# A change to a kernel

A Trainium2 kernel in raw Bass. Each change is traced through the code before it is run; then its result is given, and at the end why.

## The inputs

From the reference program:

~~~python
kernel_name = 'mk_gps_d1_gnn_r8_bff6d9'
~~~

The reference program's inputs, by name, type and shape:

~~~text
x: float32 [384, 1024]
src: int32 [12288]
dst: int32 [12288]
edge_type_5: int32 [12288]
L0_gnn_edge_type_weights: float32 [4]
L0_gnn_wq: float32 [1024, 1024]
L0_gnn_bq: float32 [1024]
L0_gnn_wk: float32 [1024, 1024]
L0_gnn_bk: float32 [1024]
L0_gnn_wv: float32 [1024, 1024]
L0_gnn_bv: float32 [1024]
L0_gnn_wiq: float32 [1024, 1024]
L0_gnn_biq: float32 [1024]
L0_gnn_wik: float32 [1024, 1024]
L0_gnn_bik: float32 [1024]
L0_gnn_wiv: float32 [1024, 1024]
L0_gnn_biv: float32 [1024]
L0_gnn_wo: float32 [1024, 1024]
L0_gnn_bo: float32 [1024]
L0_mix_Wq: float32 [1024, 1024]
L0_mix_bq: float32 [1024]
L0_mix_Wk: float32 [1024, 1024]
L0_mix_bk: float32 [1024]
L0_mix_Wv: float32 [1024, 1024]
L0_mix_bv: float32 [1024]
L0_mix_Wo: float32 [1024, 1024]
L0_mix_bo: float32 [1024]
L0_ffn_base_W: float32 [1024, 1024]
L0_ffn_base_b: float32 [1024]
L0_ffn_disc_mu: float32 [8, 1024]
L0_ffn_disc_sigma: float32 [8, 1024]
L0_ffn_down_W: float32 [8, 1024, 64]
L0_ffn_down_b: float32 [8, 64]
L0_ffn_up_W: float32 [8, 64, 1024]
L0_ffn_up_b: float32 [8, 1024]
L0_ffn_conv_W: float32 [8, 1024, 1024]
L0_ffn_conv_b: float32 [8, 1024]
~~~

## The kernel

This version passes the check below. Parts that the changes do not touch are left out, as marked.

~~~python
from contextlib import ExitStack
import concourse.bass as bass
from concourse import mybir
F32 = mybir.dt.float32
F32R = mybir.dt.float32r
I32 = mybir.dt.int32
U32 = mybir.dt.uint32
ALU = mybir.AluOpType
ACT = mybir.ActivationFunctionType
X = mybir.AxisListType.X
ds = bass.ds
P = 128
N = 384
D = 1024
NT = N // P
KB = D // P
HD = 64
HALF = 512
E = 12288
CH = E // P
CJ = 3
STEPS = CH // CJ
STREAMS = 4
SP_ROWS = P // 2
DEEP = CH // STREAMS
QUARTERS = (1, 2, 3, 0)
DEAD = 262144.0
EXPERTS = 8
R = 64
EPS = 1e-5
SCALE = 1.0 / HD ** 0.5
ABSENT = -1e30
FAINTEST = 1e-30
SLOTS = 3
WARM = 21
FILL = 4
FIRST = 32
QUAD = 32
NQ = P // QUAD
JOBS = 40
SPARE = 4
A_SLOTS = (0, 1, 2, SLOTS + SPARE - 1)
A_USES = [(A_SLOTS[a % 4], a // 4) for a in range(FIRST)]
A_BANKS = (0, 1, 6, 7)
DEPTH = len(A_SLOTS) - 1
def adds(j):
    return j - j // GROUP
def slot_use(r):
    return r % SLOTS, FIRST // 4 + r // SLOTS
V2_JOBS = ((0, 1, 2, 3), (5, 6, 7, 8))
K2_FIRST = 4
GROUP = 4
SHARE = HD // GROUP
def pair_jobs(j):
    first = 9 + 4 * j
    if j == KB - 1:
        return None, first + 1, first, first + 2
    return first, first + 1, first + 2, first + 3
TAIL = [slot_use(JOBS + b) for b in range(23)]
SPARE_FIRST = (0, 0, 0, FIRST // 4)
C_USES = TAIL[:16]
E_USES = [(SLOTS + n, SPARE_FIRST[n]) for n in range(SPARE)] + TAIL[16:20]
V_USES = [(SLOTS + n, SPARE_FIRST[n] + 1) for n in range(SPARE)] + TAIL[20:23] + [(SLOTS, 2)]
BIAS_ROW = 96
def score_bank(h, t):
    return 1 if h and t == NT - 1 else 2 + 3 * h + t
V2_BANKS = ((2, 3, 4), (5, 6, 7))
C_ORDER = (((1, 0), (1, 1), (0, 0), (0, 1), (0, 2), (1, 2), (1, 3), (0, 3)),
           ((1, 0), (1, 1), (1, 2), (1, 3), (0, 0), (0, 1), (0, 2), (0, 3)))
C_BANKS = ((3, 4, 6), (0, 5, 2))
E_BANKS = ((3, 2, 6), (0, 4, 5))
V_BANKS = (1, 7)
LN_BANKS = ((6, 4, 2), (6, 4, 0))
C_ID, C_TRI, C_ONES, C_EIDX, C_ONE, C_ALL = 0, 128, 256, 384, 392, 520
def gps_layer(nc, x, out, weights, conv, down, upT, up_b, down_b, conv_b, disc, bias_cols,
              rows, edge_weights, edge_rows, edge_cols, consts):
    with ExitStack() as ctx:
        def sb(name, shape, dt):
            return ctx.enter_context(nc.sbuf_tensor(name, shape, dt))
        def sem(name):
            return ctx.enter_context(nc.semaphore(name))
        key_dram = nc.dram_tensor("key_dram", [CH, P], F32, kind="Internal").ap()
        turn_dram = [nc.dram_tensor(f"turn{h}", [P, NT * N], F32, kind="Internal").ap() for h in range(2)]
        tables = [nc.dram_tensor(f"table{g}", [N * N, 1], F32, kind="Internal").ap() for g in range(STREAMS)]
# ... lines 85 to 91 left out
        Q2 = sb("Q2", [P, KB, N], F32)
        V2 = sb("V2", [P, KB, N], F32)
        mask = sb("mask", [P, NT, N], F32)
        U = sb("U", [P, 6 * D], F32)
        x_rows = U[:, 0:NT * D].rearrange("p (t d) -> p t d", t=NT)
# ... lines 97 to 128 left out
        def raw_value(j):
            return v2_rows[:, :, j * P:(j + 1) * P] if j else mix_v.rearrange(rows_of_three, t=NT)
        ecol = v2f[:, 1536:1536 + 3 * CH]
        ekey = v2f[:, 1824:1824 + CH]
# ... lines 133 to 140 left out
        nmax = sb("nmax", [P, 2, NT], F32)
        ssum = sb("ssum", [P, 2, NT], F32)
        rsum = sb("rsum", [P, 2, NT], F32)
        tiny = sb("tiny", [P, 32], F32)
        PS = ctx.enter_context(nc.psum_tensor("PS", [P, 8, HALF], F32))
        raw += [V2[:].rearrange("p k n -> p (k n)")[:, n * D:(n + 1) * D] for n in range(3)]
        raw += [mask[:].rearrange("p t n -> p (t n)")[:, 0:D]]
        for part, k_tile, p_tile in ((w_hi, T1[0], probT[0]), (w_lo, T1[1], probT[1])):
            part += [k_tile[:].rearrange("p k n -> p (k n)")[:, n * D:(n + 1) * D] for n in range(3)]
            part += [p_tile[:].rearrange("p t n -> p (t n)")[:, 0:D]]
        row_bo = Q2[:].rearrange("p k n -> p (k n)")[:, 0:2 * D].rearrange("p (r d) -> p r d", r=2)
        k2f = U[:, NT * D:2 * NT * D]
        blank = Q2[:, 0:NT, :]
        nothing = Q2[:, NT:2 * NT, :]
        bias_rows = k2f[BIAS_ROW:BIAS_ROW + 2, 0:D]
        raw_down = k2f[:, D:D + KB * R].rearrange("p (k r) -> p k r", k=KB)
        raw_up = k2f[:, D + 512:D + 512 + KB * R].rearrange("p (k r) -> p k r", k=KB)
        raw_upb = k2f[:, 2 * D:2 * D + KB]
        raw_downb = k2f[:, 2 * D + 8:2 * D + 9]
        h_low = k2f[:, 2 * D + 16:2 * D + 16 + N]
        h_sum = k2f[:, 2 * D + 400:2 * D + 400 + N]
        xn_T = V2[:]
        sq_junk = k2f[:, 2 * D + 16:2 * D + 16 + N]
        sq_junk_act = k2f[:, 2 * D + 400:2 * D + 400 + N]
        t0h = T0[0][:].rearrange("p k n -> p (k n)")
        t0l = T0[1][:].rearrange("p k n -> p (k n)")
        wd = t0h[:, 0:KB * P].rearrange("p (k m) -> p k m", k=KB)
        hT = [t0h[:, D:D + N], t0h[:, D + N:D + 2 * N]]
        aug = [t0l[:, c * D:(c + 1) * D].rearrange("p (k m) -> p k m", k=KB) for c in range(2)]
        pc = [T2[c][:].rearrange("p k n -> p (k n)")[:, 0:D] for c in range(2)]
        disc_in = sb("disc_in", [P, 2, EXPERTS, KB], F32)
        dterm = sb("dterm", [P, 5, EXPERTS, KB], F32)
        moments = sb("moments", [P, 4, KB], F32)
        loss = sb("loss", [P, 5, EXPERTS], F32)
        pick_i = sb("pick_i", [P, 1], I32)
        w_in = [sem(f"w_in{s}") for s in range(SLOTS + SPARE)]
        hi_ready = [sem(f"hi_ready{s}") for s in range(SLOTS + SPARE)]
        lo_ready = [sem(f"lo_ready{s}") for s in range(SLOTS + SPARE)]
        w_used = [sem(f"w_used{s}") for s in range(SLOTS + SPARE)]
        cst_in = sem("cst_in")
        const_in = sem("const_in")
        ew_in = sem("ew_in")
        edges_in = sem("edges_in")
# ... lines 184 to 260 left out
        loss_sum = sem("loss_sum")
        idx_ready = sem("idx_ready")
        small_in = sem("small_in")
        convb_in = sem("convb_in")
        down_hi = sem("down_hi")
        down_ready = sem("down_ready")
        aug_hi = sem("aug_hi")
        aug_ready = sem("aug_ready")
        aug_zero = sem("aug_zero")
        hdown_done = sem("hdown_done")
        hlow_ready = sem("hlow_ready")
        h_step = sem("h_step")
        hT_hi = sem("hT_hi")
        hT_ready = sem("hT_ready")
        pc_hi = sem("pc_hi")
        base_in = sem("base_in")
        pc_zero = sem("pc_zero")
        bias_hi = sem("bias_hi")
        bias_ready = sem("bias_ready")
        pc_ready = sem("pc_ready")
        y_done = sem("y_done")
        y_ready = sem("y_ready")
        stored = sem("stored")
        block = ctx.enter_context(nc.Block())
        @block.sync
        def _(sp):
            def load_weights(slot, use, src):
                sp.wait_ge(lo_ready[slot], use + 1)
                sp.dma_start(raw[slot][:], src).then_inc(w_in[slot], 16)
            for t in range(NT):
                sp.dma_start(x_rows[:, t, 0:HALF], x[t * P:(t + 1) * P, 0:HALF]).then_inc(x_in[t][0], 16)
            sp.wait_ge(x_in[1][0], 16)
            load_weights(*A_USES[0], weights[0])
            sp.wait_ge(x_in[2][0], 16)
            load_weights(*A_USES[1], weights[1])
            sp.dma_start(cst[:, C_TRI:C_ALL], consts[:, C_TRI:C_ALL]).then_inc(cst_in, 16)
            sp.dma_start(erow_i, edge_rows).then_inc(edges_in, 16)
            sp.dma_start(ecol_i, edge_cols).then_inc(edges_in, 16)
            sp.dma_start(bias[:], bias_cols).then_inc(const_in, 16)
            sp.dma_start(disc_in[:], disc).then_inc(const_in, 16)
            load_weights(*A_USES[2], weights[2])
            for a in range(3, FIRST + 2):
                if a < FIRST:
# ... lines 304 to 315 left out
            def blocks_out(j, h):
                sp.wait_ge(block_ready, j * 6 + 3 * h + 3)
                if j:
                    sp.wait_ge(turned_in[h], 64 * j)
                sp.dma_start(turn_dram[h], blocks).then_inc(block_out, 16)
            def turned_back(j, h):
                sp.wait_ge(block_out, 16 * (2 * j + h + 1))
                if h and j:
                    sp.wait_ge(pT_ready, 2 * j)
                for c in range(NQ):
                    sp.dma_start(landing[h][c * QUAD:(c + 1) * QUAD, :].rearrange("j (a y) -> j a y", a=NQ),
                                 turn_dram[h].rearrange("(a j) (c y) -> c j a y", a=NQ, c=NQ)[c]
                                 ).then_inc(turned_in[h], 16)
# ... lines 329 to 339 left out
                load_weights(*slot_use(n + 3), weights[35 + n])
            for b in range(5, 16):
                load_weights(*C_USES[b], weights[72 + b])
                if b == 7:
                    sp.wait_ge(ml_ready, KB)
                    sp.wait_ge(score_read, KB * 6 + 1)
                if 7 <= b < 11:
                    load_weights(*E_USES[(b - 7)], weights[72 + 16 + (b - 7)])
            for e in range(4, 8):
                load_weights(*E_USES[e], weights[72 + 16 + e])
            sp.wait_ge(x2_turned, NT)
            sp.dma_start(bias_rows[0:1, :], rows[2:3, :]).then_inc(base_in, 16)
            sp.wait_ge(idx_ready, 1)
            expert = sp.value_load(pick_i[0:1, 0:1], min_val=0, max_val=EXPERTS - 1)
            sp.dma_start(raw_down, down[ds(expert, 1)].rearrange("a p k r -> (a p) k r")).then_inc(small_in, 16)
            sp.dma_start(raw_up, upT[ds(expert, 1)].rearrange("a p k r -> (a p) k r")).then_inc(small_in, 16)
            sp.dma_start(raw_upb, up_b[ds(expert, 1)].rearrange("a p k -> (a p) k")).then_inc(small_in, 16)
            sp.dma_start(raw_downb[0:R, :], down_b[ds(expert, 1)].rearrange("a r o -> (a r) o")).then_inc(small_in, 16)
            sp.dma_start(bias_rows[1:2, :], conv_b[ds(expert, 1)]).then_inc(convb_in, 16)
            for b, (s, use) in enumerate(V_USES):
                load_weights(s, use, conv[ds(expert * 8 + b, 1)].rearrange("a p n -> (a p) n"))
            for half in range(2):
                c = slice(half * HALF, (half + 1) * HALF)
                for t in range(NT):
                    sp.wait_ge(y_ready, half * NT + t + 1)
                    mine = P if half * NT + t < 2 * NT - 1 else SP_ROWS
                    sp.dma_start(out[t * P:t * P + mine, c], x_rows[0:mine, t, c]).then_inc(stored, 16)
            sp.wait_ge(stored, 16 * (2 * NT + 1))
        @block.gpsimd
        def _(pool):
            def split_lo(slot, use):
                pool.wait_ge(hi_ready[slot], use + 1)
                pool.tensor_tensor(w_lo[slot][:], raw[slot][:], w_hi[slot][:].bitcast(F32),
                                   ALU.subtract).then_inc(lo_ready[slot], 1)
            pool.dma_start(ew[:], edge_weights.partition_broadcast(P)).then_inc(ew_in, 16)
            given = [(lo_ready[s], 1) for s in range(SLOTS + SPARE)] + [
                (w_used[s], 1) for s in range(SLOTS + SPARE)] + [
                (where_ready, 2), (score_read, 1),
                (mixv_ready, 1), (mix_ready, 1), (o_summed, 1)] + [(b, 1) for b in bank_free]
            for n, (s, k) in enumerate(given):
                pool.memset(tiny[:, n:n + 1], 0.0).then_inc(s, k)
            pool.memset(blank, ABSENT).then_inc(blanked, 1)
            pool.memset(nothing, 0.0).then_inc(blanked, 1)
            pool.wait_ge(blanked, 2)
            pool.wait_ge(w_in[A_USES[0][0]], 16)
            for g in QUARTERS:
                pool.dma_start(tables[g].rearrange("(t p n) o -> p t (n o)", t=NT, p=P),
                               nothing if g else blank).then_inc(scattered[g], 16)
            pool.wait_ge(key_calc, 1)
            pool.dma_start(key_dram, erow[:, 0:P]).then_inc(key_out, 16)
            pool.wait_ge(prep, 7)
            pool.wait_ge(scattered[0], 16)
            pool.dma_start(tables[0][::N + 1, :].rearrange("(t p) o -> p (t o)", p=P),
                           ew[:, 3:4].broadcast_to([P, NT]), allow_slow_non_contiguous=True).then_inc(scattered[0], 16)
            for k in range(CH):
                g = QUARTERS[k % STREAMS]
                pool.wait_ge(where_ready, k // CJ + 3)
                pool.wait_ge(scattered[g], 16 * (k // STREAMS + 1 + (g == 0)))
                pool.indirect_dma_start(
                    tables[g], bass.IndirectOffsetOnAxis(ap=where[:, k:k + 1], axis=0),
                    evalue[:, k:k + 1], None, bounds_check=N * N - 1,
                    oob_is_err=False).then_inc(scattered[g], 16)
            for g, into in [(1, later[0]), (2, later[1]), (3, later[2]), (0, mask[:])]:
                pool.wait_ge(scattered[g], 16 * (DEEP + 1 + (g == 0)))
# ... lines 404 to 407 left out
            def mix_lo(j):
                pool.wait_ge(mh_ready, j + 1)
                high, low = (T2[c][:, j, :].rearrange(rows_of_three, t=NT) for c in range(2))
                pool.tensor_tensor(low, raw_value(j), high.bitcast(F32),
                                   ALU.subtract).then_inc(ml_ready, 1)
            def out_lo(j):
                pool.wait_ge(oh_ready, j + 1)
                high, low = (T0[c][:, j, :].rearrange("p (t a i) -> p a t i", t=NT, a=NQ) for c in range(2))
                pool.tensor_tensor(low, attn_o.rearrange("p (a t i) -> p a t i", t=NT, a=NQ), high.bitcast(F32),
                                   ALU.subtract).then_inc(ol_ready, 1)
            def values(j):
                mine = v2_rows[:, :, j * P:(j + 1) * P].rearrange("p t (h d) -> p t h d", h=2)
                pool.wait_ge(v_copied, 2 * NT)
                if j:
                    pool.wait_ge(pv_done, 2 * j)
                pool.tensor_copy(vs[:, :, :, 0:HD], mine).then_inc(vh_ready, 1)
                pool.wait_ge(vh_ready, j + 1)
                pool.tensor_tensor(vs[:, :, :, HD:P], mine, vs[:, :, :, 0:HD].bitcast(F32),
                                   ALU.subtract).then_inc(vs_ready, 1)
# ... lines 427 to 441 left out
            pool.wait_ge(feat_ready, KB // GROUP)
            pool.dma_start(x_rows, x.rearrange("(t p) d -> p t d", p=P)).then_inc(xr_in, 16)
            for j in range(KB - GROUP, KB):
                mix_lo(j)
                pool.wait_ge(ml_ready, j + 1)
            out_lo(KB - 1)
            pool.wait_ge(ol_ready, KB)
            pool.wait_ge(w_used[C_USES[15][0]], C_USES[15][1] + 2)
            pool.memset(t0l[:, 0:2 * D].bitcast(F32), 0.0).then_inc(aug_zero, 1)
            pool.wait_ge(aug_zero, 1)
            pool.memset(hT[0][R:P, :].bitcast(F32), 0.0).then_inc(aug_zero, 1)
            pool.wait_ge(aug_zero, 2)
            pool.memset(hT[1][R:P, :].bitcast(F32), 0.0).then_inc(aug_zero, 1)
            pool.wait_ge(aug_zero, 3)
            pool.memset(hT[0][R:R + 1, :].bitcast(F32), 1.0).then_inc(aug_zero, 1)
            pool.wait_ge(aug_zero, 4)
            pool.memset(hT[0][BIAS_ROW:BIAS_ROW + 2, :].bitcast(F32), 1.0).then_inc(aug_zero, 1)
            pool.wait_ge(aug_zero, 5)
            for part in range(2):
                pool.memset(pc[part][BIAS_ROW:P, :].bitcast(F32), 0.0).then_inc(pc_zero, 1)
                pool.wait_ge(pc_zero, part + 1)
            split_lo(*E_USES[7])
        @block.scalar
        def _(act):
            def split_hi(slot, use):
                act.wait_ge(w_in[slot], use * 16 + 16)
                act.wait_ge(w_used[slot], use + 1)
                act.activation(w_hi[slot][:], raw[slot][:], ACT.Copy).then_inc(hi_ready[slot], 1)
            def guess_rstd(n):
                t = n % NT
                act.wait_ge(var_ready, t + 3)
                act.activation(rstd[:, 1, t:t + 1], rstd[:, 0, t:t + 1], ACT.Sqrt).then_inc(rstd_guess, 1)
            def norm_rows(which, done):
                guess_rstd(NT * which)
                guess_rstd(NT * which + 1)
                act.wait_ge(rstd_ready, 2)
                act.activation(xn_rows[:, 1, :], x_rows[:, 1, :], ACT.Identity, scale=rstd[:, 2, 1:2],
                               bias=rstd[:, 3, 1:2]).then_inc(done, 1)
                guess_rstd(NT * which + 2)
            def turned(t, which=0):
                b = LN_BANKS[which][t]
                return PS[:, b:b + 2, :].rearrange("p b (k n) -> p (b k) n", k=4), slice(t * P, (t + 1) * P)
            for t in range(NT):
                act.dma_start(x_rows[:, t, HALF:D], x[t * P:(t + 1) * P, HALF:D]).then_inc(x_in[t][1], 16)
            act.dma_start(cst[:, 0:C_TRI], consts[:, 0:C_TRI]).then_inc(id_in, 16)
            act.wait_ge(warm_ready, 1)
# ... lines 488 to 490 left out
            act.wait_ge(shift_ready, 1)
            act.activation(xn_rows[:, 0, :], x_rows[:, 0, :], ACT.Identity, scale=rstd[:, 2, 0:1],
                           bias=rstd[:, 3, 0:1]).then_inc(xn_first, 1)
            act.wait_ge(var_ready, 2)
            act.activation(rstd[:, 1, 1:NT], rstd[:, 0, 1:NT], ACT.Sqrt).then_inc(rstd_guess, 1)
            for t in range(NT):
                act.wait_ge(xt_turned, t + 1)
                banks, r = turned(t)
                ks = slice(0, 4 if t == 2 else KB)
                act.activation(xT[0][:, ks, r], banks[:, ks, :], ACT.Copy).then_inc(xt_hi, 1)
                if t == 0:
                    split_hi(*A_USES[0])
# ... lines 503 to 510 left out
            for a in range(FIRST):
# ... lines 512 to 519 left out
                act.activation(Q2[:, j, :] if m == 3 else [T0, T1, T2][m][0][:, j, :],
                               PS[:, A_BANKS[a % 4], 0:N], ACT.Identity,
                               bias=bias[:, a:a + 1]).then_inc(bank_free[a % 4] if m == 3 else evac_hi, 1)
                if a == KB:
                    act.wait_ge(cst_in, 16)
                    act.activation(head_ones[:], cst[:, C_ONES:C_ONES + P], ACT.Copy).then_inc(aprep, 1)
            def v2_out(half):
                slot, use = slot_use(V2_JOBS[half][3])
                for t in range(NT):
                    if half and t < NT - 1:
                        act.wait_ge(v_tile, t + 1)
                    else:
                        act.wait_ge(w_used[slot], use + 2)
                    act.activation(v2_rows[:, t, half * HALF:(half + 1) * HALF], PS[:, V2_BANKS[half][t], :],
                                   ACT.Copy).then_inc(v_copied, 1)
            def k2_hi(j, r):
                slot, use = slot_use(r)
                act.wait_ge(w_used[slot], use + 2)
                act.activation(k_part[0], PS[:, 0, 0:N], ACT.Identity,
                               bias=bias[:, 4 * KB + j:4 * KB + j + 1]).then_inc(kh_ready, 1)
            def q2_hi(j):
                if j:
                    act.wait_ge(score_done, 6 * j)
                act.activation(q_part[0][:], Q2[:, j, :], ACT.Copy).then_inc(qh_ready, 1)
            for r in range(9):
                if r < 8:
# ... lines 546 to 555 left out
            def turned_hi(j, h):
                act.wait_ge(turned_in[h], 64 * (j + 1))
                act.wait_ge(pv_done, 2 * j + h)
                act.activation(probT[0][:].rearrange("p m (a x) -> p a m x", a=NQ),
                               landing[h].rearrange("p (a m x) -> p a m x", a=NQ, m=NT),
                               ACT.Copy).then_inc(pT_hi, 1)
            def pair(j):
                rk, rq, rm, rv = pair_jobs(j)
                last = j == KB - 1
                ahead = [slot_use(9 + 4 * j + n) for n in range(1, 5)]
                def exps(h):
                    act.wait_ge(nmax_ready, j * 2 + (h + 1))
                    for t in range(NT):
                        act.activation(prob[:, h, t, :], prob[:, h, t, :], ACT.Exp, bias=nmax[:, h, t:t + 1],
                                       scale=SCALE, accum_out=ssum[:, h, t:t + 1]).then_inc(exp_done, 1)
                def normalise(h):
                    act.wait_ge(recip_done, j * 2 + (h + 1))
                    for t in range(NT):
                        act.activation(prob[:, h, t, :], prob[:, h, t, :], ACT.Copy,
                                       scale=rsum[:, h, t:t + 1]).then_inc(prob_ready, 1)
                def square(dst, bank, n, r):
                    slot, use = slot_use(r)
                    act.wait_ge(w_used[slot], use + 2)
                    act.activation(dst, PS[:, bank, 0:N], ACT.Square,
                                   bias=bias[:, n * KB + j:n * KB + j + 1]).then_inc(sq_done, 1)
# ... lines 581 to 615 left out
                if j % GROUP == GROUP - 1:
                    act.wait_ge(feat_added, adds(j))
                    act.activation(feat[0].rearrange(rows_of_three, t=NT), feat_sum, ACT.Copy).then_inc(feat_hi, 1)
                turned_hi(j, 0)
                mix_value(j, rv)
                if j:
                    out_hi(j - 1)
            def mix_value(j, rv):
                slot, use = slot_use(rv)
                act.wait_ge(w_used[slot], use + 2)
                act.wait_ge(vs_ready, j + 1)
                act.activation(raw_value(j), PS[:, 1, 0:N].rearrange(rows_of_three, t=NT), ACT.Identity,
                               bias=bias[:, 8 * KB + j:8 * KB + j + 1]).then_inc(mixv_ready, 1)
            def pv_copy(j, h):
                act.wait_ge(pv_done, j * 2 + (h + 1))
                if j and h == 0:
                    act.wait_ge(ol_ready, j)
                rows_in_psum = slice(64 * (1 - h), 64 * (1 - h) + 64)
                act.activation(attn_o[64 * h:64 * h + 64, :], PS[rows_in_psum, 7, 0:N],
                               ACT.Copy).then_inc(pv_copied, 1)
            def mix_hi(j):
                act.wait_ge(mix_ready, j + 2)
                act.activation(T2[0][:, j, :].rearrange(rows_of_three, t=NT), raw_value(j),
                               ACT.Copy).then_inc(mh_ready, 1)
            def out_hi(j):
                act.wait_ge(o_summed, j * 2 + 3)
                act.activation(T0[0][:, j, :].rearrange("p (t a i) -> p a t i", t=NT, a=NQ),
                               attn_o.rearrange("p (a t i) -> p a t i", t=NT, a=NQ), ACT.Copy).then_inc(oh_ready, 1)
            for j in range(KB):
                pair(j)
# ... lines 646 to 654 left out
            def x2_high(t):
                act.wait_ge(x2_turned, t + 1)
                banks, r = turned(t, 1)
                act.activation(xT[0][:, :, r], banks, ACT.Copy).then_inc(x2_hi, 1)
            def x2_copy(t):
                act.wait_ge(x2_done, t + 1)
                banks, r = turned(t, 1)
                act.activation(xn_T[:, :, r], banks, ACT.Copy).then_inc(x2_copied, 1)
            act.wait_ge(pv_done, 2 * KB)
            for b in range(5, 16):
# ... lines 665 to 683 left out
            act.wait_ge(x2_copied, NT)
            for k in range(3, KB):
                if k > 3:
                    act.wait_ge(moment_sq, k - 3)
                act.activation(sq_junk_act, xn_T[:, k, :], ACT.Square,
                               accum_out=moments[:, 1, k:k + 1]).then_inc(moment_sq, 1)
            split_hi(*E_USES[7])
            for b in range(5):
                split_hi(*V_USES[b])
            act.wait_ge(hdown_done, 1)
            act.activation(h_low[0:R, :], PS[R:2 * R, 7, 0:N], ACT.Copy).then_inc(hlow_ready, 1)
            split_hi(*V_USES[5])
            act.wait_ge(h_step, 2)
            act.activation(hT[0][0:R, :], h_sum[0:R, :], ACT.Copy).then_inc(hT_hi, 1)
            split_hi(*V_USES[6])
            split_hi(*V_USES[7])
            for half in range(2):
                slot, use = V_USES[4 * half + 3]
                act.wait_ge(w_used[slot], use + 2)
                act.activation(pc[0][0:BIAS_ROW, half * HALF:(half + 1) * HALF], PS[0:BIAS_ROW, V_BANKS[half], :],
                               ACT.Copy).then_inc(pc_hi, 1)
            act.wait_ge(y_ready, 2 * NT)
            act.dma_start(out[2 * P + SP_ROWS:3 * P, HALF:D], x_rows[SP_ROWS:P, NT - 1, HALF:D]).then_inc(stored, 16)
        @block.vector
        def _(dve):
            normed = [0]
            def step(ins):
                normed[0] += 1
                ins.then_inc(norm_step, 1)
                dve.wait_ge(norm_step, normed[0])
            def half_stats(t, c):
                dve.bn_stats(stats[:, t, c, :], x_rows[:, t, c * HALF:(c + 1) * HALF]).then_inc(norm_step, 1)
                normed[0] += 1
            def row_stats(t):
                dve.wait_ge(norm_step, normed[0])
                step(dve.bn_aggr(mv[:, t, :], stats[:, t, :, :].rearrange("p c s -> p (c s)")))
                dve.tensor_scalar(rstd[:, 0, t:t + 1], mv[:, t, 1:2], EPS, None, ALU.add).then_inc(var_ready, 1)
            def row_norm(which, t, done):
                v, y, z, m = (rstd[:, c, t:t + 1] for c in range(4))
                dve.wait_ge(rstd_guess, t + 3)
                step(dve.reciprocal(y, y))
                step(dve.tensor_tensor(z, y, y, ALU.mult))
                step(dve.tensor_tensor(z, z, v, ALU.mult))
                step(dve.tensor_scalar(z, z, -0.5, 1.5, ALU.mult, ALU.add))
                step(dve.tensor_tensor(z, z, y, ALU.mult))
                dve.scalar_tensor_tensor(out=m, in0=mv[:, t, 0:1], scalar=-1.0, in1=z,
                                         op0=ALU.mult, op1=ALU.mult).then_inc(rstd_ready, 1)
                if which or t != 1:
                    dve.tensor_scalar(xn_rows[:, t, :], x_rows[:, t, :], mv[:, t, 0:1], z,
                                      ALU.subtract, ALU.mult).then_inc(done, 1)
            def turned(t, which=0):
                b = LN_BANKS[which][t]
                return PS[:, b:b + 2, :].rearrange("p b (k n) -> p (b k) n", k=4), slice(t * P, (t + 1) * P)
            dve.memset(w_lo[2][:, 0:P + HALF].bitcast(F32), 0.0).then_inc(warm_ready, 1)
            def first_stats(t):
                for c in range(2):
                    dve.wait_ge(x_in[t][c], 16)
                    half_stats(t, c)
            def first_var(ts):
                dve.wait_ge(norm_step, normed[0])
                for t in ts:
                    dve.bn_aggr(mv[:, t, :], stats[:, t, :, :].rearrange("p c s -> p (c s)")).then_inc(norm_step, 1)
                normed[0] += len(ts)
                dve.wait_ge(norm_step, normed[0])
                c = slice(ts[0], ts[-1] + 1)
                dve.tensor_scalar(rstd[:, 0, c], mv[:, c, 1], EPS, None, ALU.add).then_inc(var_ready, 1)
            def first_roots(ts, guess):
                c = slice(ts[0], ts[-1] + 1)
                v, y, z = (rstd[:, n, c] for n in range(3))
                dve.wait_ge(rstd_guess, guess)
                step(dve.reciprocal(y, y))
                step(dve.tensor_tensor(z, y, v, ALU.mult))
                step(dve.scalar_tensor_tensor(out=z, in0=z, scalar=-0.5, in1=y, op0=ALU.mult, op1=ALU.mult))
                step(dve.scalar_tensor_tensor(out=z, in0=z, scalar=1.5, in1=y, op0=ALU.add, op1=ALU.mult))
# ... lines 758 to 769 left out
            def split_weights(slot, use):
                dve.wait_ge(hi_ready[slot], use + 1)
                dve.tensor_tensor(w_lo[slot][:], raw[slot][:], w_hi[slot][:].bitcast(F32),
                                  ALU.subtract).then_inc(lo_ready[slot], 1)
# ... lines 774 to 794 left out
            dve.scalar_tensor_tensor(out=erow[:, 0:P], in0=erow[:, 0:P], scalar=float(N), in1=erow[:, P:2 * P],
                                     op0=ALU.mult, op1=ALU.add).then_inc(key_calc, 1)
            split_weights(*A_USES[1])
            dve.wait_ge(aprep, 2)
            dve.tensor_tensor(ew[:], ew_t[:, 0:4], ew_t[:, 4:8], ALU.add).then_inc(prep, 1)
            dve.wait_ge(prep, 6)
            dve.tensor_scalar(ew[:], ew[:], 1.0 / SCALE, FAINTEST, ALU.mult, ALU.max).then_inc(prep, 1)
            src_c, dst_c, type_c = (ecol[:, c * CH:(c + 1) * CH] for c in range(3))
            dve.scalar_tensor_tensor(out=ekey[:], in0=src_c, scalar=float(N), in1=dst_c,
                                     op0=ALU.mult, op1=ALU.add).then_inc(prep, 1)
            dve.wait_ge(prep, 8)
            dve.wait_ge(cst_in, 16)
# ... lines 807 to 811 left out
            for w in range(1, 5):
                dve.wait_ge(prep, 12 + w)
                dve.tensor_tensor(typed[0], typed[0], typed[w], ALU.add).then_inc(prep, 1)
            dve.wait_ge(prep, 17)
            for a in range(2, DEPTH + 1):
                split_weights(*A_USES[a])
            def job(a):
# ... lines 819 to 829 left out
                dve.scalar_tensor_tensor(out=where[:, these], in0=dup[:, these], scalar=DEAD,
                                         in1=ekey[:, these], op0=ALU.mult,
                                         op1=ALU.add).then_inc(where_ready, 1)
                if 0 < a < FIRST + 2 - DEPTH:
                    split_weights(*(A_USES[a + DEPTH] if a + DEPTH < FIRST else slot_use(a + DEPTH - FIRST)))
# ... lines 835 to 841 left out
            def flat(table):
                return table.rearrange("p t n -> p (t n)")
            def fold_table(g):
                dve.wait_ge(table_in[0], 16)
                dve.wait_ge(table_in[g], 16)
                if g > 1:
                    dve.wait_ge(mask_step, g - 1)
                dve.copy_predicated(flat(later[0]), flat(later[g]).bitcast(U32), flat(later[g])).then_inc(mask_step, 1)
            def merge_tables():
                dve.wait_ge(first_mask_in, 16)
                dve.wait_ge(mask_step, STREAMS - 2)
                dve.copy_predicated(flat(mask[:]), flat(later[0]).bitcast(U32), flat(later[0])).then_inc(mask_step, 1)
                dve.wait_ge(mask_step, STREAMS - 1)
# ... lines 855 to 867 left out
            def k2_lo(j):
                dve.wait_ge(kh_ready, j + 1)
                dve.scalar_tensor_tensor(out=k_part[1], in0=PS[:, 0, 0:N],
                                         scalar=bias[:, 4 * KB + j:4 * KB + j + 1], in1=k_part[0].bitcast(F32),
                                         op0=ALU.add, op1=ALU.subtract).then_inc(kl_ready, 1)
            def q2_lo(j):
                dve.wait_ge(qh_ready, j + 1)
                dve.tensor_tensor(q_part[1][:], Q2[:, j, :], q_part[0][:].bitcast(F32),
                                  ALU.subtract).then_inc(ql_ready, 1)
# ... lines 877 to 887 left out
            def pv_sum(j, h):
                r = slice(64 * h, 64 * h + 64)
                dve.wait_ge(pv_copied, j * 2 + (h + 1))
                dve.scalar_tensor_tensor(out=attn_o[r, :], in0=PS[r, 7, 0:N],
                                         scalar=bias[r, 5 * KB + j:5 * KB + j + 1], in1=attn_o[r, :],
                                         op0=ALU.add, op1=ALU.add).then_inc(o_summed, 1)
            def turned_lo(j, h):
                dve.wait_ge(pT_hi, 2 * j + h + 1)
                dve.tensor_tensor(probT[1][:].rearrange("p m (a x) -> p a m x", a=NQ),
                                  landing[h].rearrange("p (a m x) -> p a m x", a=NQ, m=NT),
                                  probT[0][:].rearrange("p m (a x) -> p a m x", a=NQ).bitcast(F32),
                                  ALU.subtract).then_inc(pT_ready, 1)
            def pair(j):
# ... lines 901 to 915 left out
                def reciprocals(h):
                    dve.wait_ge(exp_done, j * 6 + (3 * h + 3))
                    dve.reciprocal(rsum[:, h, :], ssum[:, h, :]).then_inc(recip_done, 1)
                def turn_blocks(h):
                    dve.wait_ge(block_out, 16 * (2 * j + h))
                    for t in range(NT):
                        dve.wait_ge(prob_ready, j * 6 + 3 * h + t + 1)
                        dve.transpose(blocks.rearrange("p (c m t i) -> p t m c i", c=NQ, m=NT, t=NT)[:, t],
                                      prob[:, h, t, :].rearrange("p (m c i) -> p m c i", m=NT, c=NQ)
                                      ).then_inc(block_ready, 1)
# ... lines 926 to 943 left out
                dve.wait_ge(sq_done, 2 * j + 2)
                dve.tensor_tensor(sq_q, sq_q, sq_k, ALU.add).then_inc(sq_summed, 1)
                if j:
                    pv_sum(j - 1, 1)
                if j % GROUP:
# ... lines 949 to 951 left out
                    dve.tensor_tensor(feat_sum, feat_sum, sq_q.rearrange(rows_of_three, t=NT),
                                      ALU.add).then_inc(feat_added, 1)
                split_weights(*ahead[3])
                if j % GROUP == GROUP - 1:
# ... lines 956 to 973 left out
            def add_rows(r):
                if r:
                    dve.wait_ge(res_ready, r * NT)
                for t in range(NT):
                    dve.tensor_tensor(x_rows[:, t, :], x_rows[:, t, :], row_bo[:, r, :], ALU.add).then_inc(res_ready, 1)
            def add_sums(half, t):
                c = slice(half * HALF, (half + 1) * HALF)
                if half and t < NT - 1:
                    dve.wait_ge(c_done, t + 1)
                else:
                    slot, use = C_USES[8 * half + 7]
                    dve.wait_ge(w_used[slot], use + 2)
                dve.tensor_tensor(x_rows[:, t, c], PS[:, C_BANKS[half][t], :], x_rows[:, t, c],
                                  ALU.add).then_inc(x2_ready, 1)
            def x2_low(t):
                dve.wait_ge(x2_hi, t + 1)
                banks, r = turned(t, 1)
                dve.tensor_tensor(xT[1][:, :, r], banks, xT[0][:, :, r].bitcast(F32),
                                  ALU.subtract).then_inc(x2_done, 1)
# ... lines 993 to 1021 left out
            dve.wait_ge(x2_copied, NT)
            dve.tensor_reduce(moments[:, 0, :], xn_T, X, ALU.add).then_inc(moment_done, 1)
            for k in range(3):
                if k:
# ... lines 1026 to 1029 left out
            def lstep(ins):
                ls[0] += 1
                ins.then_inc(loss_step, 1)
                dve.wait_ge(loss_step, ls[0])
# ... lines 1034 to 1063 left out
            def split_p(half):
                c = slice(half * HALF, (half + 1) * HALF)
                dve.wait_ge(pc_hi, half + 1)
                dve.tensor_tensor(pc[1][0:BIAS_ROW, c], PS[0:BIAS_ROW, V_BANKS[half], :],
                                  pc[0][0:BIAS_ROW, c].bitcast(F32), ALU.subtract).then_inc(pc_ready, 1)
            split_weights(*V_USES[0])
            dve.wait_ge(convb_in, 16)
            dve.wait_ge(base_in, 16)
            dve.wait_ge(pc_zero, 2)
            dve.tensor_copy(pc[0][BIAS_ROW:BIAS_ROW + 2, :], bias_rows).then_inc(bias_hi, 1)
            dve.wait_ge(bias_hi, 1)
            dve.tensor_tensor(pc[1][BIAS_ROW:BIAS_ROW + 2, :], bias_rows,
                              pc[0][BIAS_ROW:BIAS_ROW + 2, :].bitcast(F32), ALU.subtract).then_inc(bias_ready, 1)
            for b in (1, 2, 3):
                split_weights(*V_USES[b])
            dve.wait_ge(hlow_ready, 1)
            dve.tensor_tensor(h_sum[0:R, :], PS[0:R, 7, 0:N], h_low[0:R, :], ALU.add).then_inc(h_step, 1)
            dve.wait_ge(h_step, 1)
            dve.tensor_scalar(h_sum[0:R, :], h_sum[0:R, :], raw_downb[0:R, :], 0.0, ALU.add, ALU.max).then_inc(h_step, 1)
            split_weights(*V_USES[4])
            split_weights(*V_USES[5])
            dve.wait_ge(hT_hi, 1)
            dve.tensor_tensor(hT[1][0:R, :], h_sum[0:R, :], hT[0][0:R, :].bitcast(F32), ALU.subtract).then_inc(hT_ready, 1)
            split_weights(*V_USES[6])
            split_weights(*V_USES[7])
            split_p(0)
            split_p(1)
            def final_rows(half):
                c = slice(half * HALF, (half + 1) * HALF)
                for t in range(NT):
                    dve.wait_ge(y_done, half * NT + t + 1)
                    dve.tensor_tensor(x_rows[:, t, c], PS[:, E_BANKS[half][t], :], x_rows[:, t, c],
                                      ALU.add).then_inc(y_ready, 1)
            final_rows(0)
            final_rows(1)
        @block.tensor
        def _(pe):
            def turn(t, turned, which=0, halves=False):
                for k in range(KB):
                    last = pe.transpose(PS[:, LN_BANKS[which][t] + k // 4, (k % 4) * P:(k % 4 + 1) * P],
                                        xn_rows[:, t, k * P:(k + 1) * P], ident)
                    if halves and k == 3:
                        last.then_inc(turned, 1)
                last.then_inc(turned, 1)
            def column_job(slot, use, src, bank):
                o = PS[:, bank, 0:N]
                pe.wait_ge(hi_ready[slot], use + 1)
                for part in range(2):
                    for k in range(KB):
                        pe.matmul(o, w_hi[slot][:, k * P:(k + 1) * P], src[part][:, k, :],
                                  start=(k == 0 and part == 0), stop=False)
                pe.wait_ge(lo_ready[slot], use + 2)
                for k in range(KB):
                    wl = w_lo[slot][:, k * P:(k + 1) * P]
                    last = pe.matmul(o, wl, src[0][:, k, :], start=False, stop=(k == KB - 1))
                last.then_inc(w_used[slot], 1)
            def rows_of(bank, src, weights_in, part, slot, kp, k2, t, start, stop):
                return pe.matmul(bank, src[part][:, 2 * kp + k2, t * P:(t + 1) * P],
                                 weights_in[slot][:, k2 * HALF:(k2 + 1) * HALF], start=start, stop=stop)
            def row_block(slot, use, src, banks, kp, first, final=False):
                pe.wait_ge(hi_ready[slot], use + 1)
                for part in range(2):
                    for k2 in range(2):
                        for t in range(NT):
                            rows_of(banks[t], src, w_hi, part, slot, kp, k2, t,
                                    first and part == 0 and k2 == 0, False)
                pe.wait_ge(lo_ready[slot], use + 2)
                for k2 in range(2):
                    for t in range(NT):
                        last = rows_of(banks[t], src, w_lo, 0, slot, kp, k2, t, False, final and k2 == 1)
                last.then_inc(w_used[slot], 1)
            def row_tile(bank, src, t, kp, uses, first, final):
                lasts = []
                for n, (slot, use) in enumerate(uses):
# ... lines 1138 to 1162 left out
            def first_part(r, ks):
                for k in ks:
                    pe.matmul(PS[:, A_BANKS[0], r], w_hi[A_SLOTS[0]][:, k * P:(k + 1) * P],
                              xT[0][:, k, r], start=(r.start == 0 and k == 0), stop=False)
            def whole_part(a, wide, part, start, stop):
                for k in range(KB):
                    last = pe.matmul(PS[:, A_BANKS[a], 0:N], wide[A_SLOTS[a]][:, k * P:(k + 1) * P],
                                     xT[part][:, k, :], start=(start and k == 0), stop=(stop and k == KB - 1))
                return last
# ... lines 1172 to 1184 left out
            pe.wait_ge(lo_ready[A_SLOTS[0]], 2)
            whole_part(0, w_lo, 0, False, True).then_inc(w_used[A_SLOTS[0]], 1)
            whole_part(1, w_hi, 1, False, False)
            pe.wait_ge(lo_ready[A_SLOTS[1]], 2)
            whole_part(1, w_lo, 0, False, True).then_inc(w_used[A_SLOTS[1]], 1)
            for a in range(2, FIRST):
                pe.wait_ge(bank_free[a % 4], a // 4 + 1)
# ... lines 1192 to 1222 left out
            def pv(j, h):
                pe.wait_ge(pT_ready, j * 2 + (h + 1))
                pe.wait_ge(vs_ready, j + 1)
                pe.wait_ge(o_summed, j * 2 + (h + 1))
                for m in range(NT):
                    for part in range(2):
                        last = pe.matmul(PS[:, 7, 0:N], vs[:, m, h, :], probT[part][:, m, :],
                                         start=(m == 0 and part == 0), stop=(m == NT - 1 and part == 1))
                last.then_inc(pv_done, 1)
            def coefficients(j):
                pe.wait_ge(feat_hi, j // GROUP + 1)
                pe.matmul(PS[:, 0, 0:N], head_ones[:], feat[0], start=True, stop=False)
                pe.wait_ge(feat_ready, j // GROUP + 1)
                pe.matmul(PS[:, 0, 0:N], head_ones[:], feat[1], start=False, stop=True).then_inc(coeff_done, 1)
            pe.wait_ge(aprep, 3)
            for j in range(KB):
# ... lines 1239 to 1267 left out
            for half in range(2):
                banks = [PS[:, b, :] for b in C_BANKS[half]]
                uses = C_USES[8 * half:8 * half + 8]
                for b in range(half == 0, 5 if half else 8):
                    mixer, kp = C_ORDER[half][b]
                    pe.wait_ge(ml_ready if mixer else ol_ready, 2 * kp + 2)
                    row_block(*uses[b], T2 if mixer else T0, banks, kp, b == 0, b == 7)
                    if half == 0 and b in (1, 2):
                        pv(KB - 1, b - 1)
            pe.wait_ge(ol_ready, KB)
            for t in range(NT):
                lasts = row_tile(banks[t], T0, t, 1, uses[5:8], False, True)
                if t < NT - 1:
                    lasts[2].then_inc(c_done, 1)
# ... lines 1282 to 1285 left out
                last.then_inc(w_used[slot], 1)
            pe.wait_ge(x2n_ready, 2)
            turn(1, x2_turned, 1)
            for t in range(NT):
                pe.wait_ge(x2_done, t + 1)
                if t == NT - 1:
                    pe.wait_ge(x2_copied, 1)
                lasts = row_tile(PS[:, E_BANKS[0][t], :], xT, t, 0, E_USES[0:4], True, False)
                if t == 0:
                    pe.wait_ge(x2n_ready, 3)
                    turn(2, x2_turned, 1)
            for (slot, use), last in zip(E_USES[0:4], lasts):
                last.then_inc(w_used[slot], 1)
            pe.wait_ge(x2_copied, NT)
            for b in range(4):
                row_block(*E_USES[4 + b], xT, [PS[:, n, :] for n in E_BANKS[1]], b, b == 0)
                if b == 0:
                    pe.wait_ge(cst_in, 16)
                    pe.wait_ge(loss_step, 7)
                    pe.matmul(PS[:, 7, 0:EXPERTS], ones_f32, loss[:, 0, :], start=True, stop=True).then_inc(loss_sum, 1)
            def y_sums(half):
                c = slice(half * HALF, (half + 1) * HALF)
                pe.wait_ge(pc_ready, half + 1)
                for t in range(NT):
                    r = slice(t * P, (t + 1) * P)
                    o = PS[:, E_BANKS[half][t], :]
                    pe.matmul(o, hT[0][:, r], pc[0][:, c], start=False, stop=False)
                    pe.matmul(o, hT[1][:, r], pc[0][:, c], start=False, stop=False)
                    pe.matmul(o, hT[0][:, r], pc[1][:, c], start=False, stop=True).then_inc(y_done, 1)
            def x_down():
                pe.wait_ge(down_ready, 1)
                for k in range(KB):
                    for part in range(2):
                        last = pe.matmul(PS[:, 7, 0:N], wd[:, k, :], xT[part][:, k, :],
                                         start=(k == 0 and part == 0), stop=(k == KB - 1 and part == 1))
                last.then_inc(hdown_done, 1)
            x_down()
            pe.wait_ge(aug_ready, 2)
            for b, (s, use) in enumerate(V_USES):
                half, kp = b // 4, b % 4
                o = PS[:, V_BANKS[half], :]
                if b == 4:
                    pe.wait_ge(h_step, 1)
                pe.wait_ge(hi_ready[s], use + 1)
                for k2 in range(2):
                    for part in range(2):
                        pe.matmul(o, aug[part][:, 2 * kp + k2, :], w_hi[s][:, k2 * HALF:(k2 + 1) * HALF],
                                  start=(kp == 0 and k2 == 0 and part == 0), stop=False)
                pe.wait_ge(lo_ready[s], use + 2)
                for k2 in range(2):
                    last = pe.matmul(o, aug[0][:, 2 * kp + k2, :], w_lo[s][:, k2 * HALF:(k2 + 1) * HALF],
                                     start=False, stop=(kp == 3 and k2 == 1))
                last.then_inc(w_used[s], 1)
            pe.wait_ge(hT_ready, 1)
# ... lines 1340 to 1342 left out
def columns(w):
    return w.reshape(KB, P, KB, P).transpose(2, 1, 0, 3).reshape(KB, P, D)
def halves(w):
    return w.reshape(4, 2, P, 2, HALF).transpose(3, 0, 2, 1, 4).reshape(8, P, D)
def kernel(**inputs):
    import numpy as np
# ... lines 1349 to 1351 left out
    first = [columns(a["gnn_" + n].T) for n in ("wq", "wk", "wv", "wiq")]
# ... lines 1353 to 1395 left out
    args = {k: nc.dram_tensor(k, v.shape, mybir.dt.from_np(v.dtype), kind="ExternalInput").ap()
            for k, v in arrays.items()}
    out = nc.dram_tensor("out", (N, D), F32, kind="ExternalOutput").ap()
# ... lines 1399 to 1402 left out
~~~

## The check

Each version is built for the chip and then run in the instruction-level simulator with its race detector on. The run must end, and the outputs must be finite and agree with the reference within bounds. A version can fail by a data race, a semaphore race, a deadlock, NaN or inf, wrong values, a read of memory that it has not written, or a refusal by the build. The simulator fills memory that was never written with NaN and refuses most reads of bytes that still belong to an earlier tile.

## Change 1, to the kernel above

~~~diff
--- before.py
+++ after.py
@@ -159,6 +159,7 @@
         raw_downb = k2f[:, 2 * D + 8:2 * D + 9]
         h_low = k2f[:, 2 * D + 16:2 * D + 16 + N]
         h_sum = k2f[:, 2 * D + 400:2 * D + 400 + N]
+        y_copy = Q2[:].rearrange("p k n -> p (k n)")[:, 2 * D:2 * D + HALF]
         xn_T = V2[:]
         sq_junk = k2f[:, 2 * D + 16:2 * D + 16 + N]
         sq_junk_act = k2f[:, 2 * D + 400:2 * D + 400 + N]
@@ -279,6 +280,8 @@
         bias_ready = sem("bias_ready")
         pc_ready = sem("pc_ready")
         y_done = sem("y_done")
+        y_copied = sem("y_copied")
+        y_pooled = sem("y_pooled")
         y_ready = sem("y_ready")
         stored = sem("stored")
         block = ctx.enter_context(nc.Block())
@@ -358,13 +361,19 @@
             sp.dma_start(bias_rows[1:2, :], conv_b[ds(expert, 1)]).then_inc(convb_in, 16)
             for b, (s, use) in enumerate(V_USES):
                 load_weights(s, use, conv[ds(expert * 8 + b, 1)].rearrange("a p n -> (a p) n"))
-            for half in range(2):
-                c = slice(half * HALF, (half + 1) * HALF)
-                for t in range(NT):
-                    sp.wait_ge(y_ready, half * NT + t + 1)
-                    mine = P if half * NT + t < 2 * NT - 1 else SP_ROWS
-                    sp.dma_start(out[t * P:t * P + mine, c], x_rows[0:mine, t, c]).then_inc(stored, 16)
-            sp.wait_ge(stored, 16 * (2 * NT + 1))
+            def store(t, c):
+                sp.dma_start(out[t * P:(t + 1) * P, c], x_rows[:, t, c]).then_inc(stored, 16)
+            for t in (1, 2):
+                sp.wait_ge(y_ready, t)
+                store(t, slice(0, HALF))
+            sp.wait_ge(y_pooled, 1)
+            store(0, slice(0, HALF))
+            for t in range(2):
+                sp.wait_ge(y_ready, t + 3)
+                store(t, slice(HALF, D))
+            sp.wait_ge(y_ready, 5)
+            sp.dma_start(out[2 * P:2 * P + SP_ROWS, HALF:D], x_rows[0:SP_ROWS, 2, HALF:D]).then_inc(stored, 16)
+            sp.wait_ge(stored, 16 * 7)
         @block.gpsimd
         def _(pool):
             def split_lo(slot, use):
@@ -461,6 +470,8 @@
                 pool.memset(pc[part][BIAS_ROW:P, :].bitcast(F32), 0.0).then_inc(pc_zero, 1)
                 pool.wait_ge(pc_zero, part + 1)
             split_lo(*E_USES[7])
+            pool.wait_ge(y_copied, 1)
+            pool.tensor_tensor(x_rows[:, 0, 0:HALF], y_copy, x_rows[:, 0, 0:HALF], ALU.add).then_inc(y_pooled, 1)
         @block.scalar
         def _(act):
             def split_hi(slot, use):
@@ -702,7 +713,9 @@
                 act.wait_ge(w_used[slot], use + 2)
                 act.activation(pc[0][0:BIAS_ROW, half * HALF:(half + 1) * HALF], PS[0:BIAS_ROW, V_BANKS[half], :],
                                ACT.Copy).then_inc(pc_hi, 1)
-            act.wait_ge(y_ready, 2 * NT)
+            act.wait_ge(y_done, 1)
+            act.activation(y_copy, PS[:, E_BANKS[0][0], :], ACT.Copy).then_inc(y_copied, 1)
+            act.wait_ge(y_ready, 5)
             act.dma_start(out[2 * P + SP_ROWS:3 * P, HALF:D], x_rows[SP_ROWS:P, NT - 1, HALF:D]).then_inc(stored, 16)
         @block.vector
         def _(dve):
@@ -1088,14 +1101,15 @@
             split_weights(*V_USES[7])
             split_p(0)
             split_p(1)
-            def final_rows(half):
+            def final_rows(half, t):
                 c = slice(half * HALF, (half + 1) * HALF)
-                for t in range(NT):
-                    dve.wait_ge(y_done, half * NT + t + 1)
-                    dve.tensor_tensor(x_rows[:, t, c], PS[:, E_BANKS[half][t], :], x_rows[:, t, c],
-                                      ALU.add).then_inc(y_ready, 1)
-            final_rows(0)
-            final_rows(1)
+                dve.wait_ge(y_done, half * NT + t + 1)
+                dve.tensor_tensor(x_rows[:, t, c], PS[:, E_BANKS[half][t], :], x_rows[:, t, c],
+                                  ALU.add).then_inc(y_ready, 1)
+            for t in (1, 2):
+                final_rows(0, t)
+            for t in range(NT):
+                final_rows(1, t)
         @block.tensor
         def _(pe):
             def turn(t, turned, which=0, halves=False):
~~~

### Trace

**Step 1. The hunks.**
- Hunk 1 adds `y_copy`, flat columns 2048 to 2559 of `Q2`, shape [128, 512] fp32.
- Hunk 2 adds semaphores `y_copied` and `y_pooled`.
- Hunk 3 (sync) reorders the stores of `x_rows` to `out`, with new waits on `y_ready` and `y_pooled`; the final wait is `stored` 112.
- Hunk 4 (Pool) adds `y_copy` into `x_rows[:, 0, 0:HALF]` after `y_copied`, and increments `y_pooled`.
- Hunk 5 (ScalarE) copies PSUM bank `E_BANKS[0][0]` = 3 to `y_copy` after `y_done` 1; its store waits `y_ready` 5 instead of 6.
- Hunk 6 (VectorE) drops tile (half 0, t 0) from `final_rows`, leaving five adds.

**Step 2. Semaphore counts.** VectorE runs (0,1), (0,2), (1,0), (1,1), (1,2). It waits `y_done` 2, 3, 4, 5, 6 and raises `y_ready` to 1, 2, 3, 4, 5.
- Sync: `y_ready` 1 stores t=1 half 0, 2 stores t=2 half 0, and `y_pooled` 1 stores t=0 half 0.
- Then `y_ready` 3 stores t=0 half 1, 4 stores t=1 half 1, and 5 stores rows 256 to 319 of half 1.
- ScalarE at `y_ready` 5 stores rows 320 to 383 of half 1.

Each wait matches the add that writes the stored tile. `y_ready` has one producer, and each new semaphore has one increment. The stores number 2+1+2+1 on sync plus 1 on ScalarE, which is 7, and 16·7 = 112 equals the old `16 * (2 * NT + 1)`. All of `out` is covered once.

**Step 3. A cycle?** ScalarE's `wait_ge(y_done, 1)` comes after both `pc_hi` increments. `y_sums(0)` needs `pc_ready` 1, which needs `pc_hi` 1 only. Pool's new wait is its last, after `split_lo(*E_USES[7])`, so no earlier Pool work is held back. Sync waits `y_pooled` after all its loads are issued. The calls of `y_sums` lie in lines 1340 to 1342, left out. No printed wait closes a loop.

**Step 4. Legality and bank 3.** The Trainium skill's page "PSUM — Partial Sum Buffer" states that GpSimd cannot reach PSUM and that two engines must not touch one bank and quadrant together. Pool's operands `y_copy` and `x_rows` are both SBUF, fp32, [128, 512], starting at partition 0. ScalarE reads bank 3 after `y_done` 1, which is attached to the `stop=True` matmul of t=0. The same page states that matmuls complete in program order, so all writes to bank 3 have ended. TensorE goes on to banks 2, 6, 0, 4, 5. VectorE reads banks 2, 6, 0, 4, 5, and banks 1 and 7 in `split_p`. Its last printed read of bank 3 is `add_sums(0, 0)`, in the C phase. Bank 3 has one reader at the end.

**Step 5. Who used the bytes of `y_copy` before?** `Q2` has 8·384 = 3072 columns, so 2559 is in bounds.
- `row_bo` is columns 0 to 2047, which is disjoint.
- `blank` is 0 to 1151.
- `nothing` is 1152 to 2303 and overlaps 2048 to 2303.
- `Q2[:, 5, :]` (1920 to 2303) and `Q2[:, 6, :]` (2304 to 2687) overlap.
- `raw`'s spare slots lie in `V2` and `mask`; `w_hi` and `w_lo` lie in `T1` and `probT`; `pc` lies in `T2`. None of these printed aliases touches `Q2`.

Do the old readers finish before ScalarE overwrites? The table fills that read `nothing` count on `scattered[g]`, and Pool waits for the full count before reading the tables back. `mask` and everything after depend on that. `q2_hi(5)` and `q2_hi(6)` signal `qh_ready`, and `q2_lo` signals `ql_ready`. VectorE's later waits and increments, down to `pc_ready`, feed TensorE's `y_done`, which ScalarE awaits. Aliases in lines 85 to 140 are left out. ScalarE writes all 512 columns on 128 partitions before Pool reads, ordered by `y_copied`. The printed lines show no open hazard on these bytes.

**Step 6. Pool on `x_rows[:, 0, 0:HALF]`.** Earlier writers are Pool's reload DMA (`xr_in`), then VectorE's `add_rows` and `add_sums`. Earlier readers are the statistics and the second normalisation, whose calls are left out. The chain into Pool is `y_copied` ← `y_done` 1 ← `pc_ready` 1, incremented by `split_p(0)` on VectorE.

Does that chain cover the read by the t=0 normalise? TensorE's `pe.wait_ge(x2n_ready, 2)` and `pe.wait_ge(x2n_ready, 3)` precede `y_sums`, and the `row_norm` read of `x_rows[:, t, :]` carries `done`. The writes by `add_sums` were awaited before the statistics could read them. ScalarE's `norm_rows` reads only t=1. While Pool adds, VectorE writes t=1 and t=2 of half 0 and all of half 1, which are other columns of `U`. The only later reader is sync's store, behind `y_pooled` 1. The access is ordered on both sides.

**Step 7. Neighbours on Pool.** The previous instruction, `split_lo(*E_USES[7])`, uses slot `TAIL[19]` = `slot_use(59)`, slot 2. It touches `w_lo[2]`, `raw[2]` and `w_hi[2]`, none of which the new add touches. The Trainium skill's page "GPSIMD Engine Reference" warns that consecutive Pool instructions are no barrier between cores, but no data passes between these two. Sharing the port pair with VectorE blocks one instruction for a time and changes no value.

**Step 8. Neighbours on ScalarE.** The preceding copy writes `pc[0][0:BIAS_ROW, 512:1024]` from bank 7; the new copy uses bank 3 and `Q2`. The following store reads `x_rows[SP_ROWS:P, 2, HALF:D]`, ordered by `y_ready` 5, the add of (1,2).

**Step 9. Waits removed.** VectorE loses `wait_ge(y_done, 1)`, and its first wait for 2 implies it. Sync loses the wait for `y_ready` 6, a value that no longer occurs, and no printed line still waits for it.

**Step 10. Values.** An fp32 copy of bank 3 followed by an fp32 add to `x_rows` forms the same sum that VectorE formed directly. `Q2` is declared F32, so no rounded dtype enters.

**Step 11. Weighing.** Counts balance, no cycle appears, operands are legal and the arithmetic is unchanged. The riskiest new access is ScalarE's write to `y_copy` inside `Q2`, closed by `act.wait_ge(y_done, 1)`, which follows every printed use of those columns. Next is Pool's in-place add, closed by `pool.wait_ge(y_copied, 1)` and `sp.wait_ge(y_pooled, 1)`. The remaining risk sits in omitted aliases. The version is expected to pass.

Verdict before the run: it passes the check (chance of passing: 88 in 100).

### Result

The version passed the check. It also gave the right result on a Trainium2 chip.

## Why change 1 passed

A near version failed with a data race:

~~~text
PsumBankConflict: PSUM bank conflict (core 0): DVE READ(PS) and the earlier PE WRITE(PS) both use PSUM bank 5, partitions 0-31, and nothing orders them: the earlier instruction is PE instruction #2523 and engine DVE is only synchronized with PE instructions through #2520.
Prior Instruction I-6291 :  PE Matmult out=[dt.float32@PS_set+2816:[[4096, 128], [1, 256]]] in=[dt.float32r@T2_lo_set+768:[[3072, 128], [1, 256]], dt.float32r@T0_hi_set+1280:[[3072, 128], [1, 128]]] start_tensor_calc=False stop_tensor_calc=True tile_size=(128, 128) tile_position=(0, 0)  update:S[y_done]++1
[cut]
~~~

From that version to this one (the hunks that bear on the fault; 3 others are left out):

~~~diff
--- before.py
+++ after.py
@@ -1102,16 +1102,13 @@
             split_p(0)
             split_p(1)
-            def final_rows(done, half, t, own):
-                c = slice(half * HALF + own.start, half * HALF + own.stop)
-                dve.wait_ge(y_done, done)
-                dve.tensor_tensor(x_rows[:, t, c], PS[:, E_BANKS[half][t], own], x_rows[:, t, c],
+            def final_rows(half, t):
+                c = slice(half * HALF, (half + 1) * HALF)
+                dve.wait_ge(y_done, half * NT + t + 1)
+                dve.tensor_tensor(x_rows[:, t, c], PS[:, E_BANKS[half][t], :], x_rows[:, t, c],
                                   ALU.add).then_inc(y_ready, 1)
-            whole = slice(0, HALF)
-            final_rows(2, 0, 1, whole)
-            final_rows(3, 0, 2, whole)
-            final_rows(4, 1, 0, whole)
-            final_rows(5, 1, 1, whole)
-            final_rows(6, 1, 2, slice(0, PIECE))
-            final_rows(7, 1, 2, slice(PIECE, HALF))
+            for t in (1, 2):
+                final_rows(0, t)
+            for t in range(NT):
+                final_rows(1, t)
         @block.tensor
         def _(pe):
@@ -1322,15 +1319,12 @@
                     pe.matmul(PS[:, 7, 0:EXPERTS], ones_f32, loss[:, 0, :], start=True, stop=True).then_inc(loss_sum, 1)
             def y_sums(half):
+                c = slice(half * HALF, (half + 1) * HALF)
                 pe.wait_ge(pc_ready, half + 1)
                 for t in range(NT):
                     r = slice(t * P, (t + 1) * P)
-                    wide = PIECE if half and t == NT - 1 else HALF
-                    for first in range(0, HALF, wide):
-                        c = slice(half * HALF + first, half * HALF + first + wide)
-                        o = PS[:, E_BANKS[half][t], first:first + wide]
-                        pe.matmul(o, hT[0][:, r], pc[0][:, c], start=False, stop=False)
-                        pe.matmul(o, hT[1][:, r], pc[0][:, c], start=False, stop=False)
-                        pe.matmul(o, hT[0][:, r], pc[1][:, c], start=False,
-                                  stop=(first + wide == HALF)).then_inc(y_done, 1)
+                    o = PS[:, E_BANKS[half][t], :]
+                    pe.matmul(o, hT[0][:, r], pc[0][:, c], start=False, stop=False)
+                    pe.matmul(o, hT[1][:, r], pc[0][:, c], start=False, stop=False)
+                    pe.matmul(o, hT[0][:, r], pc[1][:, c], start=False, stop=True).then_inc(y_done, 1)
             def x_down():
                 pe.wait_ge(down_ready, 1)
~~~

The change sends the (half 0, t 0) tile from PSUM bank 3 through ScalarE into `y_copy`, then through Pool into `x_rows`. It holds because each of the six `E_BANKS` is read at the tail by one engine, after its last matmul. The rule comes from the Trainium skill's page "PSUM — Partial Sum Buffer": two engines on one bank and quadrant collide even on different columns.

In `y_sums`, `y_done` rises once per bank, on the `stop=True` matmul over `PS[:, E_BANKS[half][t], :]`. So `act.wait_ge(y_done, 1)` frees bank 3, and `dve.wait_ge(y_done, half * NT + t + 1)` frees banks 2, 6, 0, 4, 5 at counts 2 to 6. `y_copied` and `y_pooled` order the SBUF hops.

The near version split `E_BANKS[1][2]` = bank 5 into `PIECE` halves and incremented `y_done` after each. VectorE's read in `final_rows(6, 1, 2, slice(0, PIECE))` waited only for the first half, which matches "synchronized … through #2520". The second half's three matmuls, ending at #2523 (I-6291, 256 columns, `stop_tensor_calc=True`), still wrote bank 5. By the skill page such an overlap in time also collides on a chip; that version on a chip: not run.

The trace in hindsight. The last remark of step 7 does not apply here: `split_p` and `final_rows` are `tensor_tensor` instructions with one input in PSUM and one in SBUF, and such an instruction does not contend with Pool for the shared port pair. Steps 2 and 4 decided it: each `y_done` wait matches a whole bank's `stop=True` matmul, bank 3 has one final reader, and the stores total 7, giving 112.

Steps 3, 5 and 6 rested partly on left-out lines: the calls of `y_sums`, the omitted aliases, the table read-back, the scores' use of `ql_ready`, and the calls of the second normalisation. The race detector raised nothing on `y_copy` inside `Q2` or on Pool's add, which settles those doubts for the check. The chip run gave the right result.

To carry over. When a change moves or splits the evacuation of a PSUM tile, check that each reader's wait counts the last matmul into that whole bank, not only into the columns it reads. Also check that no second engine touches the bank at that time.
